# A change to a kernel

A Trainium2 kernel in raw Bass. Each change is traced through the code before it is run; then its result is given, and at the end why.

## The inputs

From the reference program:

~~~python
kernel_name = 'mk_vit_tower_cls_d2_tok_img1024_r4_7c70e9'
~~~

The reference program's inputs, by name, type and shape:

~~~text
x: float32 [32, 3, 96, 96]
cls_tok: float32 [1, 1, 256]
L0_tok_W: float32 [256, 768]
L0_tok_b: float32 [256]
L0_tok_cls_token: float32 [1, 1, 256]
L0_tok_pos_embed: float32 [1, 37, 256]
L0_attn_Wq: float32 [256, 256]
L0_attn_Wk: float32 [256, 256]
L0_attn_Wv: float32 [256, 256]
L0_attn_Wo: float32 [256, 256]
L0_ffn_w_gate: float32 [8, 256]
L0_ffn_w_in: float32 [8, 1024, 256]
L0_ffn_w_out: float32 [8, 256, 1024]
L1_attn_Wq: float32 [256, 256]
L1_attn_bq: float32 [256]
L1_attn_Wk: float32 [256, 256]
L1_attn_bk: float32 [256]
L1_attn_Wv: float32 [128, 256]
L1_attn_bv: float32 [128]
L1_attn_Wqv: float32 [512, 256]
L1_attn_bqv: float32 [512]
L1_attn_Ws: float32 [1, 48]
L1_attn_bs: float32 [1]
L1_attn_Wf: float32 [256, 256]
L1_attn_bf: float32 [256]
L1_attn_Wr1: float32 [512, 256]
L1_attn_br1: float32 [512]
L1_attn_Wr2: float32 [256, 512]
L1_attn_br2: float32 [256]
L1_attn_g1: float32 [256]
L1_attn_b1: float32 [256]
L1_attn_g2: float32 [256]
L1_attn_b2: float32 [256]
L1_ffn_W_fc: float32 [1024, 256]
L1_ffn_ln_w: float32 [1024]
L1_ffn_ln_b: float32 [1024]
L1_ffn_W_proj: float32 [256, 1024]
~~~

## The kernel

This version passes the check below. Parts that the changes do not touch are left out, as marked.

~~~python
from contextlib import ExitStack
import numpy as np
import concourse.bass as bass
from concourse import mybir
F32 = mybir.dt.float32
F32R = mybir.dt.float32r
BF16 = mybir.dt.bfloat16
ALU = mybir.AluOpType
ACT = mybir.ActivationFunctionType
AX = mybir.AxisListType.X
B, IMG, PATCH, CIN = 32, 96, 16, 3
D, H, HD, E, HID = 256, 16, 16, 8, 1024
S = (IMG // PATCH) ** 2 + 2
G = 3
R = G * S
T = -(-B // G)
LAST_SKIP = (G * T - B) * S
P = 128
NP = CIN * PATCH * PATCH // P
DC = D // P
HC = HID // P
RK = 8
QK = 32
HF = H // 2
VW = RK * HD
VE = VW + RK + 1
EPS = 1e-5
LOG_ZERO = -30000.0
# ... lines 29 to 35 stand in the diff
RW = BS + 1
A_P, A_QKV, A_O, A_END = np.cumsum([0, NP * D, DC * 3 * D, DC * D]).tolist()
W2 = VW + RK + H
C_QK, C_V, C_G, C_F, C_R1, C_R2, C_END = np.cumsum([0, DC * 2 * D, DC * W2, DC * E, DC * D, DC * 2 * D, 4 * D]).tolist()
CHUNK = C_END // E
PV_GROUPS = [(0, 3), (3, 3), (6, 3), (9, 3), (12, 2), (14, 2)]
GS = 12
MS = 11
def constants():
    c = np.zeros((P, CW), np.float32)
    c[:, CI:CI + P] = np.eye(P)
    p = np.arange(P)
    c[:, CH:CH + HF] = p[:, None] // HD == np.arange(HF)
    c[:, CB:CB + G] = np.where(p[:, None] // S == np.arange(G), 0.0, LOG_ZERO)
    c[:, CT:CT + E * E] = (np.arange(E)[None, :] < np.arange(E)[:, None]).astype(np.float32).ravel()
    inv = (np.float32(1.0) / np.float32(10000.0) ** (np.arange(0, HD, 2, dtype=np.float32) / np.float32(HD)))
    ang = (p % S).astype(np.float32)[:, None] * inv.astype(np.float32)[None, :]
# ... lines 53 to 59 stand in the diff
def since(eng, sem, value):
    if not isinstance(value, int) or value > 0:
        eng.wait_ge(sem, value)
def vit_tower(nc, x_tiles, consts, vectors, rows, w_a, w_c, wqv, w_in, w_out, fc, proj, lnw, out):
    with ExitStack() as ctx:
        def sb(name, shape, dt=F32):
            return ctx.enter_context(nc.sbuf_tensor(name, shape, dt))
        def sems(names):
            return [ctx.enter_context(nc.semaphore(n)) for n in names.split()]
        cst = sb("cst", [P, CW])
# ... lines 70 to 73 left out
        wa = sb("wa", [P, 2, A_END], F32R)
        wc = sb("wc", [P, 2, C_END], F32R)
        we_h = sb("we_h", [P, DC, E, D], F32R)
        we_l = sb("we_l", [P, DC, E, D], F32R)
        ebuf = sb("ebuf", [P, 2, HC * D])
# ... lines 79 to 82 left out
        k_exp = sb("k_exp", [P, 2, HF, R])
        q_exp = sb("q_exp", [P, 2, G, R + S])
        sc = sb("sc", [P, H, S])
# ... lines 86 to 94 left out
        x2 = sb("x2", [P, D])
        r2 = sb("r2", [P, D])
        x3 = sb("x3", [P, D])
# ... lines 98 to 100 left out
        cmask = sb("cmask", [P, HF * S], BF16)
        half = sb("half", [P, 1])
        ones = sb("ones", [P, P])
        small = sb("small", [P, 6 * 20])
        smax = sb("smax", [P, H])
        rinv0 = sb("rinv0", [P, H])
        gl = sb("gl", [P, 8, E])
        g8 = sb("g8", [P, 2, E, E])
        qvs = sb("qvs", [P, T, H])
        cb = sb("cb", [P, H])
        vtab = sb("vtab", [P, VW + RK])
# ... lines 112 to 118 stand in the diff
        qk_rows = raw[:, T * D:(T + 2) * D]
        r_rows = raw[:, (T + 2) * D:(T + 4) * D]
        ptf = pt[:].rearrange("p h r -> p (h r)")
        r32 = x_raw[:, 0:4 * R]
        y4 = x_raw[:, 4 * R:6 * R].rearrange("p (c r) -> p c r", c=DC)
        rh = xs[:, 0, 0:4 * R].rearrange("p (j r) -> p j r", j=4)
        rl = xs[:, 1, 0:4 * R].rearrange("p (j r) -> p j r", j=4)
# ... lines 126 to 136 stand in the diff
        score = ctx.enter_context(nc.psum_tensor("score", [P, 2, 512], F32))
        tb = [ctx.enter_context(nc.psum_tensor(f"tb{i}", [P, 512], F32)) for i in range(2)]
        bz = ctx.enter_context(nc.psum_tensor("bz", [P, 512], F32))
        bk2 = lambda i: score[:, i, :]
        cst_in, vec_in, row_in, wp_in, wqkv_in, wo_in, wc_in, wqv_in, x_in, expert_in, fc_in, lnw_in, stored = sems(
            "cst_in vec_in row_in wp_in wqkv_in wo_in wc_in wqv_in x_in expert_in fc_in lnw_in stored")
        init, table, wa_hi, wa_lo, wc_split, x_split, prep, prep_mm = sems(
            "init table wa_hi wa_lo wc_split x_split prep prep_mm")
        patch_mm, embedded, qkv_mm, roped_parts, roped, v0_ready, qkT_mm = sems(
            "patch_mm embedded qkv_mm roped_parts roped v0_ready qkT_mm")
        q_ready, k_ready, s_mm, s_max, shifted, exps, pt_mm, pt_even, pt_odd = sems(
            "q_ready k_ready s_mm s_max shifted exps pt_mm pt_even pt_odd")
        pv0_mm, rinv0_ready, o_ready, wo_mm, res0 = sems("pv0_mm rinv0_ready o_ready wo_mm res0")
        combined, we_hi, we_lo = sems("combined we_hi we_lo")
        gate_mm, gate_step, gate_exp, moe_mm, moe_scaled, moe_acc = sems(
            "gate_mm gate_step gate_exp moe_mm moe_scaled moe_acc")
        qk1_mm, v1_mm, qk1_out, qkT1_mm, v1_ready, v1_moved, pv1_mm, pv1_out, mix_step, mix_exp, x1_kept = sems(
# ... lines 154 to 161 stand in the diff
            return dict(stat=stat, rstd=rstd, normed=normed, at=small[:, at * 20:(at + 1) * 20])
        def turn_place(name):
            mm, hi, lo = sems(f"{name}_mm {name}_hi {name}_lo")
            return dict(mm=mm, hi=hi, lo=lo)
        nA, n1, n2, n3, n4 = (norm_place(f"norm{i}", i) for i in range(5))
        nD = norm_place("normD", 5)
        tA, tO, t1, t2, t3, t4, tD = (turn_place(n) for n in ("xT", "oT", "c1T", "c2T", "attT", "c3T", "dT"))
        aff2, aff4 = sems("aff2 aff4")
        dve_passed, gp_passed = sems("dve_passed gp_passed")
        block = ctx.enter_context(nc.Block())
        @block.sync
        def _(sp):
            sp.dma_start(x_raw[:], x_tiles[0]).then_inc(x_in, 16)
            sp.dma_start(raw[:, A_P:A_QKV], w_a[:, A_P:A_QKV]).then_inc(wp_in, 16)
            sp.dma_start(row[:], rows).then_inc(row_in, 16)
            sp.dma_start(cst[:], consts).then_inc(cst_in, 16)
            sp.dma_start(raw[:, A_QKV:A_O], w_a[:, A_QKV:A_O]).then_inc(wqkv_in, 16)
            sp.dma_start(raw[:, A_O:A_END], w_a[:, A_O:A_END]).then_inc(wo_in, 16)
            sp.dma_start(vec[:], vectors).then_inc(vec_in, 16)
            sp.dma_start(ptf[:, 0:4 * D], wqv).then_inc(wqv_in, 16)
            def load_expert(e):
                sp.dma_start(ebuf[:, 0, :], w_in[e]).then_inc(expert_in, 16)
                sp.dma_start(ebuf[:, 1, :], w_out[e]).then_inc(expert_in, 16)
            def load_x(t):
                sp.wait_ge(x_split, 2 * t)
                sp.dma_start(x_raw[:], x_tiles[t]).then_inc(x_in, 16)
            load_expert(0)
            sp.wait_ge(wa_hi, 3)
            sp.wait_ge(wa_lo, 3)
            sp.dma_start(raw[:], w_c).then_inc(wc_in, 16)
            load_x(1)
            with sp.Fori(1, E) as t:
                load_x(t + 1)
                sp.wait_ge(combined, t)
                load_expert(t)
            load_x(E + 1)
            load_x(E + 2)
# ... lines 199 to 206 stand in the diff
            sp.wait_ge(done, T)
            sp.dma_start(out[B * S - (R - LAST_SKIP):B * S, :], h[LAST_SKIP:R, T - 1, :]).then_inc(stored, 16)
            sp.wait_ge(stored, 16 * T)
        @block.gpsimd
        def _(gp):
            gp.memset(half[:], -0.5).then_inc(init, 1)
            gp.memset(ones[:], 1.0).then_inc(init, 1)
            gp.memset(q_exp[:], 0.0).then_inc(init, 1)
            gp.memset(v0[:], 1.0).then_inc(init, 1)
            gp.memset(v1[:], 1.0).then_inc(init, 1)
            def split_x(t):
# ... lines 218 to 222 left out
                gp.tensor_tensor(xs[:, 1, :], x_raw[:], xs[:, 0, :].bitcast(F32), ALU.subtract).then_inc(x_split, 1)
            def rstd(n, t, sem=None):
                gp.wait_ge(n["stat"], 3 * t + 3)
                gp.tensor_tensor(n["at"][0:R, 9:10], n["at"][0:R, 8:9], half[0:R], ALU.pow).then_inc(n["rstd"], 1)
            def a_step(t, split=True):
# ... lines 228 to 232 left out
                gp.tensor_tensor(rq[0:R], rc[0:R], rs[0:R], ALU.add).then_inc(roped, 1)
# ... lines 234 to 237 left out
            def a_step_wc(t):
# ... lines 239 to 242 left out
                gp.tensor_tensor(wc[:, 1, part], raw[:, part], wc[:, 0, part].bitcast(F32), ALU.subtract).then_inc(wc_split, 1)
# ... lines 244 to 248 left out
            def c1_add(t, experts):
                for e in experts:
# ... lines 251 to 255 left out
                    gp.tensor_tensor(h[0:R, t, :], h[0:R, t, :], scaled[0:R, e % 4, :], ALU.add).then_inc(moe_acc, 1)
            def c2_keep(t):
                gp.wait_ge(n2["normed"], t + 1)
                stand(gp, gp_passed)
                gp.tensor_tensor(x1b[0:R, t, :], x1[0:R], row[0:R, BF:BF + D], ALU.add).then_inc(x1_kept, 1)
            def c3_h(t):
                gp.wait_ge(n4["normed"], t + 1)
                gp.tensor_tensor(r2[0:R], r2[0:R], row[0:R, BR2:BR2 + D], ALU.add).then_inc(h_r2, 1)
                gp.wait_ge(h_r2, 2 * t + 1)
                stand(gp, gp_passed)
                gp.tensor_tensor(h[0:R, t, :], h[0:R, t, :], r2[0:R], ALU.add).then_inc(h_r2, 1)
# ... lines 267 to 279 left out
                if on[4]:
                    c3_h(i - 4)
                if on[1]:
                    c1_add(i - 1, range(4, E))
            for i in range(5):
                c_step(i, 0, i)
            with gp.Fori(5, T) as i:
                c_step(i, 0, 4)
            for i in range(T, T + 4):
                c_step(i, i - T + 1, 4)
# ... lines 290 to 296 stand in the diff
            gp.wait_ge(bw_ready, 1)
            def d_step(i, first, last):
                on = [first <= k <= last for k in range(3)]
                if on[0]:
                    rstd(nD, i)
                if on[1]:
                    d2(i - 1)
            for i in range(3):
                d_step(i, 0, i)
            with gp.Fori(3, T) as i:
# ... lines 307 to 309 left out
        def _(act):
            for i, (a, b, s) in enumerate(((A_P, A_QKV, wp_in), (A_QKV, A_O, wqkv_in), (A_O, A_END, wo_in))):
                act.wait_ge(s, 16)
                act.activation(wa[:, 0, a:b], raw[:, a:b], ACT.Copy).then_inc(wa_hi, 1)
            def turn_hi(tp, xh, src, t, free=None):
# ... lines 315 to 317 left out
                act.activation(xh[:], src, ACT.Copy).then_inc(tp["hi"], 1)
            def two(x):
                return x.rearrange("p (c r) -> p c r", c=DC)
            def affine_hi(tp, aff, y, xh, src, g, b, t, free):
                act.wait_ge(tp["mm"], t + 1)
                since(act, tp["lo"], t)
                for c in range(DC):
                    act.activation(y[:, c, :], src[:, c, :], ACT.Identity, bias=vec[:, b + c:b + c + 1],
                                   scale=vec[:, g + c:g + c + 1]).then_inc(aff, 1)
                act.wait_ge(aff, 2 * t + 2)
                since(act, *free)
                act.activation(xh[:], y[:], ACT.Copy).then_inc(tp["hi"], 1)
            def a1_x(t):
                turn_hi(tA, xth[0], two(bk[0][:, 256:256 + 2 * R]), t, (qkv_mm, t))
            def a1_v(t):
                act.wait_ge(qkv_mm, t + 1)
                since(act, pv0_mm, t)
                act.activation(v0[0:R, :, 0:HD], bk[2][0:R, 0:D].rearrange("p (h d) -> p h d", h=H),
                               ACT.Copy).then_inc(v0_ready, 1)
            def a1_q(t):
                act.wait_ge(qkT_mm, t + 1)
                since(act, s_mm, t)
                for f in range(2):
                    act.activation(qd(f),
                                   bk[2][:, f * R:(f + 1) * R].rearrange("p (b s) -> p b s", b=G),
                                   ACT.Copy).then_inc(q_ready, 1)
            def qd(f):
                return q_exp[:, f, :, 0:S]
            def softmax_exp(n):
                act.wait_ge(shifted, 2 * n + 2)
                since(act, pt_mm, 4 * n)
                for b in range(G):
                    act.activation(p_exp[0:R, :, b * S:(b + 1) * S], sc[0:R], ACT.Exp,
                                   bias=cst[0:R, CB + b:CB + b + 1], scale=SCALE).then_inc(exps, 1)
            def pt_out(n, free, groups):
                for g in groups:
# ... lines 354 to 356 left out
                    act.activation(pt[0:R, 4 * g:4 * g + 4, :], tb[g % 2][0:R, 0:4 * R].rearrange("p (h r) -> p h r", h=4),
                                   ACT.Copy).then_inc(pt_odd if g % 2 else pt_even, 1)
            def a2_o(t):
                turn_hi(tO, xth[1], two(bk2(1)[:, 0:2 * R]), t, (wo_mm, t))
            def expert_hi(e):
                act.wait_ge(combined, e + 1)
                act.activation(we_h[:, :, e, :], bz[:].rearrange("p (m n) -> p m n", m=DC), ACT.Copy).then_inc(we_hi, 1)
# ... lines 364 to 391 left out
            def c2_x(t):
                affine_hi(t2, aff2, y2, xth[1], two(tb[0][:, 0:2 * R]), G1, B1, t, (v1_mm, t))
            def c2_rows(t):
                act.wait_ge(qk1_mm, t + 1)
                since(act, qkT1_mm, t)
                act.activation(qk_rows[0:R], tb[1][0:R, :], ACT.Copy).then_inc(qk1_out, 1)
            def c3_rows(t):
                act.wait_ge(wr1_mm, t + 1)
                since(act, r1T_mm, t)
                act.activation(r_rows[0:R], bz[0:R, :], ACT.Copy).then_inc(wr1_out, 1)
            def c2_q(t):
                act.wait_ge(qkT1_mm, t + 1)
                for f in range(2):
                    act.activation(qd(f), tb[0][:, f * R:(f + 1) * R].rearrange("p (b s) -> p b s", b=G),
# ... lines 406 to 411 left out
            def c2_pv(t, groups):
                for g in groups:
# ... lines 414 to 417 left out
                    act.activation(o1[0:R, h0:h0 + k, :],
                                   score[0:R, g % 2, 0:k * VE].rearrange("p (h d) -> p h d", h=k), ACT.Copy).then_inc(pv1_out, 1)
# ... lines 420 to 422 left out
            def c3_att(t):
                turn_hi(t3, xth[2], two(bz[:, 0:2 * R]), t, (wr1_mm, t))
            def c3_x(t):
                affine_hi(t4, aff4, y4, xth[2], two(bz[:, 0:2 * R]), G2, B2, t, (wf_mm, t + 1))
            def c3_relu(t):
                act.wait_ge(r1T_mm, t + 1)
                since(act, relu_lo, t)
                for j in range(4):
                    act.activation(r32[:, j * R:(j + 1) * R], bz[:, j * R:(j + 1) * R], ACT.Relu,
                                   bias=vec[:, BR1 + j:BR1 + j + 1]).then_inc(relu_32, 1)
            def c1_scale(t, pairs):
                for p in pairs:
                    act.wait_ge(moe_mm, 4 * t + p + 1)
                    act.wait_ge(gate_step, GS * t + GS)
                    for e in (2 * p, 2 * p + 1):
                        since(act, moe_acc, E * t + e - 3)
                        act.activation(scaled[0:R, e % 4, :], bk[1 + p % 2][0:R, (e % 2) * D:(e % 2 + 1) * D], ACT.Copy,
                                       scale=gl[0:R, 7, e:e + 1]).then_inc(moe_scaled, 1)
# ... lines 441 to 471 left out
                if on[2]:
                    softmax_exp(i - 2 + T)
                if on[1]:
                    c1_scale(i - 1, (3,))
                if on[0]:
                    c1_x(i)
            for i in range(5):
                c_step(i, 0, i)
            with act.Fori(5, T) as i:
# ... lines 481 to 493 stand in the diff
                    act.wait_ge(gT_mm, 2 * t + q + 1)
                    if q == 0:
                        since(act, proj_mm, t)
                    act.activation(gth[:, 4 * q:4 * q + 4, :], score[:, q, 0:4 * R].rearrange("p (c r) -> p c r", c=4),
                                   ACT.Copy).then_inc(gT_hi, 1)
            def d_step(i, first, last):
                on = [first <= k <= last for k in range(3)]
                if on[2]:
                    d2_hi(i - 2)
# ... lines 503 to 513 left out
        def _(dve):
            V = nc.vector
            def moments(*places):
# ... lines 517 to 523 left out
                for n, src, dst, t, free in places:
                    dve.wait_ge(n["stat"], 3 * t + 2)
                    V.tensor_scalar(n["at"][0:R, 8:9], n["at"][0:R, 7:8], EPS, None, ALU.add).then_inc(n["stat"], 1)
            def normed(*places):
                for n, src, dst, t, free in places:
                    dve.wait_ge(n["rstd"], t + 1)
                    since(dve, *free)
                    V.tensor_scalar(dst, src, n["at"][0:R, 6:7], n["at"][0:R, 9:10], ALU.subtract, ALU.mult).then_inc(n["normed"], 1)
# ... lines 532 to 536 left out
            def turn_lo(tp, xh, xl, src, t):
                dve.wait_ge(tp["hi"], t + 1)
                V.tensor_tensor(xl[:], src, xh[:].bitcast(F32), ALU.subtract).then_inc(tp["lo"], 1)
            def affine_lo(tp, y, xh, xl, t):
                dve.wait_ge(tp["hi"], t + 1)
                V.tensor_tensor(xl[:], y[:], xh[:].bitcast(F32), ALU.subtract).then_inc(tp["lo"], 1)
            dve.wait_ge(init, 5)
            dve.wait_ge(row_in, 16)
            V.tensor_tensor(row[0:R, TOK:TOK + D], row[0:R, TOK:TOK + D], row[0:R, POS:POS + D], ALU.add).then_inc(table, 1)
            for i, (a, b) in enumerate(((A_P, A_QKV), (A_QKV, A_O), (A_O, A_END))):
                dve.wait_ge(wa_hi, i + 1)
# ... lines 548 to 554 stand in the diff
                dve.wait_ge(embedded, t + 1)
                norms((nA, h[0:R, t, :], xn[0:R], t, (tA["mm"], t)))
            def a1_x(t):
                turn_lo(tA, xth[0], xtl[0], two(bk[0][:, 256:256 + 2 * R]), t)
            def a1_rope(t):
                dve.wait_ge(qkv_mm, t + 1)
                since(dve, roped, t)
                qk = bk[1][0:R, :].rearrange("p (h d) -> p h d", d=HD)
                cos = cst[0:R, CC:CC + HD].unsqueeze(1).broadcast_to([R, 2 * H, HD])
                V.tensor_tensor(rc[0:R].rearrange("p (h d) -> p h d", d=HD), qk, cos, ALU.mult).then_inc(roped_parts, 1)
                for i in range(2):
                    a, b = i * HD // 2, (1 - i) * HD // 2
                    sin = cst[0:R, CS + a:CS + a + HD // 2].unsqueeze(1).broadcast_to([R, 2 * H, HD // 2])
                    V.tensor_tensor(rs[0:R].rearrange("p (h d) -> p h d", d=HD)[:, :, a:a + HD // 2],
                                    qk[:, :, b:b + HD // 2], sin, ALU.mult).then_inc(roped_parts, 1)
            def a1_k(t):
                dve.wait_ge(qkT_mm, t + 1)
                since(dve, s_mm, t)
                for f in range(2):
                    kT = bk[1][:, f * R:(1 + f) * R].unsqueeze(1).broadcast_to([P, HF, R])
                    V.tensor_tensor(k_exp[:, f], kT, hmask, ALU.mult).then_inc(k_ready, 1)
            def softmax_shift(n):
                dve.wait_ge(s_mm, n + 1)
                s = score[0:R, :, 0:HF * S].rearrange("p f (h j) -> p f h j", j=S)
# ... lines 579 to 581 left out
                for f in range(2):
                    V.tensor_tensor(sc[0:R, f * HF:(f + 1) * HF, :], s[:, f],
                                    smax[0:R, f * HF:(f + 1) * HF].unsqueeze(2).broadcast_to([R, HF, S]),
                                    ALU.subtract).then_inc(shifted, 1)
            def pt_out(n, free):
                for g in (1, 3):
# ... lines 588 to 590 left out
                    V.tensor_copy(pt[0:R, 4 * g:4 * g + 4, :],
                                  tb[1][0:R, 0:4 * R].rearrange("p (h r) -> p h r", h=4)).then_inc(pt_odd, 1)
            def a2_o(t):
                dve.wait_ge(pv0_mm, t + 1)
                o = score[0:R, 0, 0:H * (HD + 1)].rearrange("p (h d) -> p h d", h=H)
# ... lines 596 to 598 left out
                V.tensor_tensor(att[0:R].rearrange("p (h d) -> p h d", h=H), o[:, :, 0:HD],
                                rinv0[0:R].unsqueeze(2).broadcast_to([R, H, HD]), ALU.mult).then_inc(o_ready, 1)
            def a2_lo(t):
                turn_lo(tO, xth[1], xtl[1], two(bk2(1)[:, 0:2 * R]), t)
            def a2_res(t):
                dve.wait_ge(wo_mm, t + 1)
                V.tensor_tensor(h[0:R, t, :], bk2(1)[0:R, 256:512], h[0:R, t, :], ALU.add).then_inc(res0, 1)
            def expert_lo(e):
                dve.wait_ge(we_hi, e + 1)
                V.tensor_tensor(we_l[:, :, e, :], bz[:].rearrange("p (m n) -> p m n", m=DC),
                                we_h[:, :, e, :].bitcast(F32), ALU.subtract).then_inc(we_lo, 1)
# ... lines 610 to 618 left out
            for c in range(DC):
                V.tensor_tensor(tmp[:, c * VW:(c + 1) * VW].rearrange("p (r d) -> p r d", r=RK),
                                wv[:, c, 0:VW].rearrange("p (r d) -> p r d", r=RK), wso.broadcast_to([P, RK, HD]),
                                ALU.mult).then_inc(table, 1)
            V.tensor_tensor(tmp[:, 2 * VW:3 * VW].rearrange("p (r d) -> p r d", r=RK),
                            row[:, BV:BV + VW].rearrange("p (r d) -> p r d", r=RK), wso.broadcast_to([P, RK, HD]),
                            ALU.mult).then_inc(table, 1)
            dve.wait_ge(table, 6)
            V.tensor_reduce(wv[:, :, VW:VW + RK], tmp[:, 0:2 * VW].rearrange("p (c r d) -> p c r d", c=DC, r=RK),
                            AX, ALU.add).then_inc(prep, 1)
            V.tensor_reduce(vtab[:, VW:VW + RK], tmp[:, 2 * VW:3 * VW].rearrange("p (r d) -> p r d", r=RK),
                            AX, ALU.add).then_inc(prep, 1)
            V.tensor_copy(vtab[:, 0:VW], row[:, BV:BV + VW]).then_inc(prep, 1)
            bl = tmp[:, 3 * VW:3 * VW + 4]
            V.tensor_scalar(bl, cst[:, CK:CK + 4], vec[:, WSQ:WSQ + 1], float(QK) ** -0.5, ALU.mult, ALU.mult).then_inc(table, 1)
            dve.wait_ge(table, 7)
            for c in range(4):
                V.tensor_scalar(tmp[:, 3 * VW + 4 + 4 * c:3 * VW + 8 + 4 * c], bl, vec[:, BQV + c:BQV + c + 1], None,
                                ALU.mult).then_inc(table, 1)
            dve.wait_ge(prep_mm, 1)
            V.tensor_copy(wv[:, :, VW + RK:W2], bz[:, 0:2 * H].rearrange("p (c h) -> p c h", c=DC)).then_inc(prep, 1)
            V.tensor_scalar(cb[:], bz[:, 2 * H:3 * H], row[:, BS:BS + 1], None, ALU.add).then_inc(prep, 1)
# ... lines 641 to 668 left out
            def place3(t):
                dve.wait_ge(n2["normed"], t + 1)
                return n3, x1[0:R], x2[0:R], t, (t2["mm"], t)
            def place4(t):
# ... lines 673 to 675 left out
                V.tensor_tensor(r2[0:R], bz[0:R, 256:512], x1b[0:R, t, :], ALU.add).then_inc(r2_ready, 1)
                dve.wait_ge(r2_ready, t + 1)
                return n4, r2[0:R], x3[0:R], t, (t4["mm"], t)
            def c1_x(t):
                turn_lo(t1, xth[0], xtl[0], two(bk[0][:, 0:2 * R]), t)
            def c2_v_move(t):
                dve.wait_ge(v1_ready, 2 * t + 2)
                since(dve, pv1_mm, 6 * t)
                V.tensor_copy(v1[0:R, 0:VE - 1], v1_next[0:R]).then_inc(v1_moved, 1)
            def gate(t, k):
# ... lines 686 to 688 left out
                before = cst[0:R, CT:CT + E * E].rearrange("p (a b) -> p a b", a=E)
# ... lines 690 to 698 left out
                elif k == 2:
                    ins = V.tensor_scalar(g[:, 2, :], g[:, 0, :], g[:, 1, 0:1], None, ALU.subtract)
# ... lines 701 to 704 left out
                elif k == 5:
                    ins = V.tensor_tensor(g8[0:R, 1], g8[0:R, 1], before, ALU.mult)
                elif k == 6:
                    ins = V.tensor_tensor(g8[0:R, 0], g8[0:R, 0], g8[0:R, 1], ALU.add)
                elif k == 7:
                    ins = V.tensor_reduce(g[:, 4, :], g8[0:R, 0], AX, ALU.add)
                elif k == 8:
                    dve.wait_ge(gate_exp, t + 1)
                    ins = V.scalar_tensor_tensor(g[:, 5, :], g[:, 4, :], 1.5, g[:, 3, :], ALU.is_lt, ALU.mult)
                elif k == 9:
                    ins = V.tensor_reduce(g[:, 6, 0:1], g[:, 5, :], AX, ALU.add)
                elif k == 10:
                    ins = V.reciprocal(g[:, 6, 1:2], g[:, 6, 0:1])
                else:
                    ins = V.tensor_scalar(g[:, 7, :], g[:, 5, :], g[:, 6, 1:2], None, ALU.mult)
# ... lines 720 to 722 left out
            def c2_k(t, halves):
                dve.wait_ge(qkT1_mm, t + 1)
                for f in halves:
                    kT = tb[1][:, f * R:(1 + f) * R].unsqueeze(1).broadcast_to([P, HF, R])
                    V.scalar_tensor_tensor(k_exp[:, f], kT, vec[:, BK + f:BK + f + 1], hmask,
                                           ALU.add, ALU.mult).then_inc(k_ready, 1)
            def c2_v(t):
                dve.wait_ge(v1_mm, t + 1)
                since(dve, v1_moved, t)
                V.tensor_tensor(v1_next[0:R], tb[0][0:R, 2 * R:2 * R + VE - 1], vtab[0:R], ALU.add).then_inc(v1_ready, 1)
                V.tensor_tensor(qvs[0:R, t, :], tb[0][0:R, 2 * R + VE - 1:2 * R + W2], cb[0:R], ALU.add).then_inc(v1_ready, 1)
            def mix(t, k):
# ... lines 735 to 740 left out
                rden, top, rsum = (mr[0:R, i] for i in range(3))
# ... lines 742 to 747 left out
                elif k == 1:
                    ins = V.tensor_tensor(c, o1[0:R, :, VW:VW + RK], over(rden), ALU.mult)
                elif k == 2:
                    dve.wait_ge(v1_ready, 2 * t + 2)
                    ins = V.tensor_tensor(c, c, over(qvs[0:R, t, :]), ALU.add)
                elif k == 3:
                    ins = V.tensor_reduce(top, c, AX, ALU.max)
                elif k == 4:
                    ins = V.tensor_tensor(c, c, over(top), ALU.subtract)
                elif k == 5:
                    dve.wait_ge(mix_exp, t + 1)
                    ins = V.tensor_reduce(top, ex, AX, ALU.add)
                elif k == 6:
                    ins = V.reciprocal(rsum, top)
                elif k == 7:
                    ins = V.tensor_tensor(rsum, rsum, rden, ALU.mult)
                elif k == 8:
                    ins = V.tensor_tensor(w, ex, over(rsum), ALU.mult)
                elif k == 9:
                    ins = V.tensor_tensor(o, o, w.unsqueeze(3).broadcast_to([R, H, RK, HD]), ALU.mult)
                else:
# ... lines 769 to 771 left out
                    ins = V.tensor_reduce(att[0:R].rearrange("p (h d) -> p h d", h=H), o.rearrange("p h r d -> p h d r"),
                                          AX, ALU.add)
                ins.then_inc(mix_step, 1)
            def c3_att(t):
                turn_lo(t3, xth[2], xtl[2], two(bz[:, 0:2 * R]), t)
            def c3_x(t):
                affine_lo(t4, y4, xth[2], xtl[2], t)
            def c3_relu(t):
# ... lines 780 to 783 left out
                V.tensor_tensor(rl[:], r32.rearrange("p (j r) -> p j r", j=4), rh[:].bitcast(F32), ALU.subtract).then_inc(relu_lo, 1)
            def c3_res(t):
                dve.wait_ge(wr2_mm, t + 1)
                dve.wait_ge(h_r2, 2 * t + 2)
                V.tensor_tensor(h[0:R, t, :], bz[0:R, 0:D], h[0:R, t, :], ALU.add).then_inc(res1, 1)
# ... lines 789 to 836 left out
            for i in range(2):
                V.tensor_reduce(th[:, i:i + 1], ebuf[:, i, :], AX, ALU.add, apply_absolute_value=True).then_inc(tern, 1)
            dve.wait_ge(tern_mm, 1)
            V.tensor_scalar(th[:, 2:4], tb[0][:, 0:2], 0.5 / (D * HID), 0.5e-6, ALU.mult, ALU.add).then_inc(tern, 1)
            dve.wait_ge(tern, 3)
            V.tensor_scalar(th[:, 4:6], th[:, 2:4], -1.0, None, ALU.mult).then_inc(tern, 1)
            dve.wait_ge(tern, 4)
            dve.wait_ge(wo_mm, T)
            for i in range(2):
                V.tensor_scalar(wa[:, i, 0:HC * D], ebuf[:, i, :], th[:, 4 + i:5 + i], None, ALU.is_lt).then_inc(tern, 1)
            dve.wait_ge(tern, 6)
            for i in range(2):
                V.scalar_tensor_tensor(wa[:, i, 0:HC * D], ebuf[:, i, :], th[:, 2 + i:3 + i],
                                       wa[:, i, 0:HC * D].bitcast(F32), ALU.is_gt, ALU.subtract).then_inc(tern, 1)
# ... lines 851 to 857 left out
                dve.wait_ge(res1, t + 1)
                norms((nD, h[0:R, t, :], xn[0:R], t, (tD["mm"], t) if not isinstance(t, int) or t else (t1["mm"], T)))
            def d1_x(t):
                turn_lo(tD, xth[0], xtl[0], two(bk[0][:, 0:2 * R]), t)
            def d2_norm(t):
                st = mx[0:R, 0, 0:12]
                for q in range(2):
                    dve.wait_ge(gelu, 2 * t + q + 1)
                    V.bn_stats(st[:, 6 * q:6 * q + 6], gel[0:R, q * 512:(q + 1) * 512]).then_inc(g_stat, 1)
                dve.wait_ge(g_stat, 4 * t + 2)
# ... lines 868 to 876 stand in the diff
                    V.tensor_tensor(gtl[:, 4 * q:4 * q + 4, :], score[:, q, 0:4 * R].rearrange("p (c r) -> p c r", c=4),
# ... lines 878 to 892 stand in the diff
                    d2_lo(i - 2)
                if on[0]:
                    d1_norm(i)
                if on[1]:
                    d2_norm(i - 1)
                if on[2]:
                    d2_out(i - 2)
                if on[0]:
                    d1_x(i)
            for i in range(3):
# ... lines 903 to 908 left out
        def _(pe):
            def mm3(dst, lh, ll, rh_, rl_, first, last):
                pe.matmul(dst, lh, rh_, start=first, stop=False)
                pe.matmul(dst, lh, rl_, start=False, stop=False)
                return pe.matmul(dst, ll, rh_, start=False, stop=last)
            def product(dst, xh, xl, w, at, width, cols):
                a, b = cols
                for c in range(DC):
                    o = at + c * width
                    last = mm3(dst, xh[:, c, :], xl[:, c, :], w[:, 0, o + a:o + b], w[:, 1, o + a:o + b], c == 0, c == DC - 1)
                return last
            def turned(dst, x):
                for c in range(DC):
                    last = pe.transpose(dst[:, c * R:(c + 1) * R], x[0:R, c * P:(c + 1) * P], cst[0:R, CI:CI + R])
# ... lines 923 to 926 left out
            def a1_patch(t):
                pe.wait_ge(x_split, 2 * t + 2)
                since(pe, tA["lo"], t)
                for c in range(NP):
                    last = mm3(bk[0][0:R, 0:D], xs[:, 0, c * R:(c + 1) * R], xs[:, 1, c * R:(c + 1) * R],
                               wa[:, 0, A_P + c * D:A_P + (c + 1) * D], wa[:, 1, A_P + c * D:A_P + (c + 1) * D],
# ... lines 933 to 936 left out
            def a1_qkv(t):
# ... lines 938 to 940 left out
                product(bk[1][0:R, :], xth[0], xtl[0], wa, A_QKV, 3 * D, (0, 2 * D))
                product(bk[2][0:R, 0:D], xth[0], xtl[0], wa, A_QKV, 3 * D, (2 * D, 3 * D)).then_inc(qkv_mm, 1)
# ... lines 943 to 947 left out
            def scores(n, causal):
                pe.wait_ge(q_ready, 2 * n + 2)
                pe.wait_ge(k_ready, 2 * n + 2)
                for f in range(2):
                    dst = score[0:R, f, 0:HF * S]
                    if causal:
                        pe.matmul(dst, idb[0:R, 0:R], cmask[0:R], start=True, stop=False)
                    for b in range(G):
                        last = pe.matmul(dst, q_exp[:, f].rearrange("p b x -> p (b x)")[:, b * R:(b + 1) * R],
                                         k_exp[:, f, :, b * S:(b + 1) * S], start=(not causal and b == 0), stop=(b == G - 1))
                last.then_inc(s_mm, 1)
            def turn_p(n):
                pe.wait_ge(exps, 3 * n + 3)
                for g in range(4):
# ... lines 962 to 965 left out
                    for i in range(4):
                        last = pe.transpose(tb[g % 2][0:R, i * R:(i + 1) * R], p_exp[0:R, 4 * g + i, :], cst[0:R, CI:CI + R])
                    last.then_inc(pt_mm, 1)
            def a2_pv(t):
# ... lines 970 to 972 left out
                for i in range(H):
                    last = pe.matmul(score[0:R, 0, i * (HD + 1):(i + 1) * (HD + 1)], pt[0:R, i, :], v0[0:R, i, :],
# ... lines 975 to 978 left out
            def a2_wo(t):
                pe.wait_ge(tO["lo"], t + 1)
                product(bk2(1)[0:R, 256:512], xth[1], xtl[1], wa, A_O, D, (0, D)).then_inc(wo_mm, 1)
            def combine(e, m):
# ... lines 983 to 985 left out
                for c in range(HC):
                    last = pe.matmul(bz[:, m * D:(m + 1) * D], ebuf[:, 0, c * D + m * P:c * D + (m + 1) * P],
                                     ebuf[:, 1, c * D:(c + 1) * D], start=(c == 0), stop=(c == HC - 1))
# ... lines 989 to 992 left out
            pe.wait_ge(table, 3)
# ... lines 994 to 999 left out
            pe.wait_ge(table, 11)
            tmp = p_exp[:].rearrange("p h r -> p (h r)")
            for c in range(4):
                for m in range(DC):
                    pe.matmul(bz[:, m * H + 4 * c:m * H + 4 * c + 4], ptf[:, c * D + m * P:c * D + (m + 1) * P],
                              tmp[:, 3 * VW:3 * VW + 4], start=True, stop=True)
                last = pe.matmul(bz[:, 2 * H + 4 * c:2 * H + 4 * c + 4], ones[:],
# ... lines 1007 to 1038 left out
            def c1_moe(t, pairs):
                for p in pairs:
                    since(pe, moe_scaled, E * t + 2 * (p - 1))
                    for c in range(DC):
                        last = mm3(bk[1 + p % 2][0:R, :], xth[0][:, c, :], xtl[0][:, c, :],
                                   we_h[:, c, 2 * p:2 * p + 2, :].rearrange("p e d -> p (e d)"),
                                   we_l[:, c, 2 * p:2 * p + 2, :].rearrange("p e d -> p (e d)"), c == 0, c == DC - 1)
                    last.then_inc(moe_mm, 1)
            def c2_x(t):
                since(pe, pt_even, 2 * (t + T))
                since(pe, pt_odd, 2 * (t + T))
                turn(t2, tb[0][:, 0:2 * R], x2, n3["normed"], t)
            def c2_qkv(t):
                pe.wait_ge(t2["lo"], t + 1)
                product(tb[1][0:R, :], xth[1], xtl[1], wc, C_QK, 2 * D, (0, 2 * D)).then_inc(qk1_mm, 1)
                product(tb[0][0:R, 2 * R:2 * R + W2], xth[1], xtl[1], wc, C_V, W2, (0, W2)).then_inc(v1_mm, 1)
            def c2_qkT(t):
                pe.wait_ge(qk1_out, t + 1)
                pe.wait_ge(v1_ready, 2 * t + 2)
                turned(tb[0][:, 0:2 * R], qk_rows[:, 0:D])
                turned(tb[1][:, 0:2 * R], qk_rows[:, D:2 * D]).then_inc(qkT1_mm, 1)
            def c2_pv(t, groups):
# ... lines 1061 to 1063 left out
                for g in groups:
# ... lines 1065 to 1067 left out
                    for i in range(k):
                        last = pe.matmul(score[0:R, g % 2, i * VE:(i + 1) * VE], pt[0:R, h0 + i, :], v1[0:R, :],
                                         start=True, stop=True)
                    last.then_inc(pv1_mm, 1)
            def c3_att(t):
                since(pe, res1, t)
                pe.wait_ge(mix_step, MS * t + MS)
                turned(bz[:, 0:2 * R], att).then_inc(t3["mm"], 1)
            def c3_wf(t):
                pe.wait_ge(t3["lo"], t + 1)
                product(bz[0:R, 256:512], xth[2], xtl[2], wc, C_F, D, (0, D)).then_inc(wf_mm, 1)
            def c3_x(t):
                turn(t4, bz[:, 0:2 * R], x3, n4["normed"], t)
            def c3_r1(t):
                pe.wait_ge(t4["lo"], t + 1)
                product(bz[0:R, :], xth[2], xtl[2], wc, C_R1, 2 * D, (0, 2 * D)).then_inc(wr1_mm, 1)
            def c3_r1T(t):
                pe.wait_ge(wr1_out, t + 1)
                turned(bz[:, 0:2 * R], r_rows[:, 0:D])
                turned(bz[:, 2 * R:4 * R], r_rows[:, D:2 * D]).then_inc(r1T_mm, 1)
            def c3_r2(t):
                pe.wait_ge(relu_lo, t + 1)
                for j in range(4):
                    o = C_R2 + j * D
                    last = mm3(bz[0:R, 0:D], rh[:, j, :], rl[:, j, :], wc[:, 0, o:o + D], wc[:, 1, o:o + D], j == 0, j == 3)
# ... lines 1093 to 1137 left out
            pe.wait_ge(tern, 2)
            pe.wait_ge(pt_even, 2 * T)
            pe.matmul(tb[0][:, 0:2], ones[:], th[:, 0:2], start=True, stop=True).then_inc(tern_mm, 1)
            pe.wait_ge(tern, 3)
            for i in range(1, 5):
                c_step(i, 0, i)
            with pe.Fori(5, T) as i:
                c_step(i, 0, 4)
            for i in range(T, T + 4):
                c_step(i, i - T + 1, 4)
            pe.wait_ge(tern, 9)
# ... lines 1149 to 1154 stand in the diff
                pe.wait_ge(tD["lo"], t + 1)
                since(pe, gelu, 2 * t)
                for q in range(2):
                    for c in range(DC):
                        w = fct[:, c, q * 512:(q + 1) * 512]
                        pe.matmul(bk[1 + q][0:R, :], xth[0][:, c, :], w, start=(c == 0), stop=False)
# ... lines 1161 to 1179 stand in the diff
                if on[2]:
                    d2_turn(i - 2)
                if on[1]:
                    d1_fc(i - 1)
                if on[2]:
                    d2_proj(i - 2)
                if on[0]:
                    d1_x(i)
            for i in range(3):
                d_step(i, 0, i)
# ... lines 1190 to 1193 left out
def lay_out(i):
    f = np.float32
    a = {k: np.asarray(v) for k, v in i.items()}
# ... lines 1197 to 1202 left out
    xt = np.zeros((T, P, NP, G, S), f)
# ... lines 1204 to 1206 left out
    rows = np.zeros((P, RW), f)
    tok = np.concatenate([a["cls_tok"].reshape(1, D), a["L0_tok_cls_token"].reshape(1, D),
                          np.broadcast_to(a["L0_tok_b"], (S - 2, D))], 0)
    pos = np.concatenate([np.zeros((1, D), f), a["L0_tok_pos_embed"].reshape(S - 1, D)], 0)
    rows[:R, TOK:TOK + D] = np.tile(tok, (G, 1))
    rows[:R, POS:POS + D] = np.tile(pos, (G, 1))
# ... lines 1213 to 1215 left out
    vectors = np.concatenate(
        [column(a["L1_attn_g1"], 2), column(a["L1_attn_b1"], 2), column(a["L1_attn_g2"], 2), column(a["L1_attn_b2"], 2),
         column(a["L1_attn_bq"], 2), column(a["L1_attn_bk"], 2), column(a["L1_attn_br1"], 4), column(a["L1_ffn_ln_b"], HC),
         column(a["L1_attn_bqv"], 4), np.tile(ws[:QK], 4)[:, None]], 1)
    w_a = np.concatenate(
        [chunks(a["L0_tok_W"].T, NP), chunks(np.concatenate([a["L0_attn_Wq"].T, a["L0_attn_Wk"].T, a["L0_attn_Wv"].T], 1), DC),
         chunks(a["L0_attn_Wo"].T, DC)], 1)
    wv = np.concatenate([a["L1_attn_Wv"].T, np.zeros((D, W2 - VW), f)], 1)
    w_c = np.concatenate(
        [chunks(np.concatenate([a["L1_attn_Wq"].T, a["L1_attn_Wk"].T], 1), DC), chunks(wv, DC), chunks(a["L0_ffn_w_gate"].T, DC),
         chunks(a["L1_attn_Wf"].T, DC), chunks(a["L1_attn_Wr1"].T, DC), chunks(a["L1_attn_Wr2"].T, 4)], 1)
    return {
        "x_tiles": xt.reshape(T, P, NP * R), "consts": constants(), "vectors": vectors, "rows": rows,
        "w_a": w_a, "w_c": w_c, "wqv": chunks(a["L1_attn_Wqv"], 4),
        "w_in": a["L0_ffn_w_in"].reshape(E, P, HC * D), "w_out": a["L0_ffn_w_out"].transpose(0, 2, 1).reshape(E, P, HC * D),
        "fc": chunks(a["L1_ffn_W_fc"].T, DC), "proj": chunks(a["L1_ffn_W_proj"].T, HC),
        "lnw": np.broadcast_to(a["L1_ffn_ln_w"], (R, HID)),
    }
def kernel(**inputs):
# ... lines 1235 to 1237 left out
    arrays = {f"in_{k}": np.ascontiguousarray(v) for k, v in lay_out(inputs).items()}
    args = [nc.dram_tensor(k, v.shape, mybir.dt.from_np(v.dtype), kind="ExternalInput").ap() for k, v in arrays.items()]
    out = nc.dram_tensor("out_0", (B * S, D), F32, kind="ExternalOutput").ap()
    vit_tower(nc, *args, out)
    r = run(nc, [arrays], core_ids=[0])
    return r.results[0]["out_0"].reshape(B, S, D)
~~~

## The check

Each version is built for the chip and then run in the instruction-level simulator with its race detector on. The run must end, and the outputs must be finite and agree with the reference within bounds. A version can fail by a data race, a semaphore race, a deadlock, NaN or inf, wrong values, a read of memory that it has not written, or a refusal by the build. The simulator fills memory that was never written with NaN and refuses most reads of bytes that still belong to an earlier tile. The race detector takes semaphore waits and drains, with what follows from them, as order. Queue order serves between TensorE's matmuls and transposes, except in the row-tile case below; on another engine it does not order a compute instruction's write after an earlier compute instruction's read, whatever the distance. It also counts as data races, when nothing orders them, two engines on one PSUM bank and 32-partition quadrant, reads included; two matmuls from different row tiles of one tiling mode into one bank and quadrant; and two Pool instructions in which different Q7 cores both read or both write the same 16 partitions, the cores being counted from each operand's start partition. A wait on an engine's compute instruction covers its earlier compute instructions. Most reads of SBUF or PSUM bytes last written under another tensor's name are refused, padding included.

## Change 1, to the kernel above

~~~diff
--- before.py
+++ after.py
@@ -29,7 +29,8 @@
 MASKED = -1e30
 SCALE = HD ** -0.5
 CI, CH, CB, CT, CC, CS, CK, CM = np.cumsum([0, P, HF, G, E * E, HD, HD, 4]).tolist()
-CW = CM + HF * S
+CE = CM + HF * S
+CW = CE + 2
 G1, B1, G2, B2, BQ, BK, BR1, LNB, BQV, WSQ = np.cumsum([0, 2, 2, 2, 2, 2, 2, 4, HC, 4]).tolist()
 VC = WSQ + 1
 TOK, POS, BV, BF, BR2, WSO, BS = np.cumsum([0, D, D, VW, D, D, HD]).tolist()
@@ -53,7 +54,8 @@
     c[:, CC:CC + HD] = np.concatenate([np.cos(ang), np.cos(ang)], 1)
     c[:, CS:CS + HD] = np.concatenate([-np.sin(ang), np.sin(ang)], 1)
     c[:, CK:CK + 4] = p[:, None] // QK == np.arange(4)
-    c[:, CM:] = np.tile(np.where(np.arange(S)[None, :] > (p % S)[:, None], MASKED, 0.0), (1, HF))
+    c[:, CE:CW] = (0.0, EPS)
+    c[:, CM:CE] = np.tile(np.where(np.arange(S)[None, :] > (p % S)[:, None], MASKED, 0.0), (1, HF))
     return c
 def stand(eng, passed):
     eng.sem_inc(passed, 1)
@@ -112,7 +114,7 @@
         mx = sb("mx", [P, 3, H * RK])
         mr = sb("mr", [P, 3, H])
         th = sb("th", [P, 6])
-        grs = sb("grs", [P, T, 2])
+        lnw_r = sb("lnw_r", [P, HC], F32R)
         o1f = o1[:].rearrange("p h d -> p (h d)")
         rc, rs, rq = (o1f[:, i * 2 * D:(i + 1) * 2 * D] for i in range(3))
         x1b = raw[:, 0:T * D].rearrange("p (t d) -> p t d", t=T)
@@ -126,11 +128,16 @@
         fct = wa[:, 0, 0:DC * HID].rearrange("p (c n) -> p c n", c=DC)
         projt = wa[:, 1, 0:HC * D].rearrange("p (c n) -> p c n", c=HC)
         gel = ebuf[:, 0, 0:HID]
-        gw = ebuf[:, 1, 0:HID]
-        bw = ebuf[:, 0, HID:HID + D]
+        lnwc, lnwc_l = (vtab[:, i * HC:(i + 1) * HC] for i in range(2))
+        lnwc_h = lnw_r[:]
+        pw_h = ([wa[:, 0, HC * D + c * D:HC * D + (c + 1) * D] for c in range(6)]
+                + [wa[:, 1, HC * D + c * D:HC * D + (c + 1) * D] for c in range(2)])
+        pw_l = we_h[:, 1].rearrange("p e d -> p (e d)").rearrange("p (c n) -> p c n", c=HC)
+        bw = x2
+        ncs = x3
         gth = we_h[:, 0].rearrange("p e d -> p (e d)")[:, 0:HC * R].rearrange("p (c r) -> p c r", c=HC)
-        gtl = we_h[:, 1].rearrange("p e d -> p (e d)")[:, 0:HC * R].rearrange("p (c r) -> p c r", c=HC)
-        lnwt = k_exp[:].rearrange("p f h r -> p (f h r)")[:, 0:HID]
+        gtl = we_h[:, 0].rearrange("p e d -> p (e d)")[:, HC * R:2 * HC * R].rearrange("p (c r) -> p c r", c=HC)
+        gst = qvs
         ident = cst[:, CI:CI + P]
         hmask = cst[:, CH:CH + HF].unsqueeze(2).broadcast_to([P, HF, R])
         bk = [ctx.enter_context(nc.psum_tensor(f"bank{i}", [P, 512], F32)) for i in range(3)]
@@ -154,8 +161,8 @@
             "qk1_mm v1_mm qk1_out qkT1_mm v1_ready v1_moved pv1_mm pv1_out mix_step mix_exp x1_kept")
         wf_mm, r2_ready, h_r2, wr1_mm, wr1_out, r1T_mm, relu_hi, relu_32, relu_lo, wr2_mm, res1 = sems(
             "wf_mm r2_ready h_r2 wr1_mm wr1_out r1T_mm relu_hi relu_32 relu_lo wr2_mm res1")
-        tern, tern_mm, fc_mm, gelu, g_stat, g_rstd, gw_ready, gT_mm, gT_hi, gT_lo, bw_ready = sems(
-            "tern tern_mm fc_mm gelu g_stat g_rstd gw_ready gT_mm gT_hi gT_lo bw_ready")
+        tern, tern_mm, fc_mm, gelu, g_stat, g_rstd, gT_mm, gT_hi, gT_lo, bw_ready, lnw_split, pw_ready, centred = sems(
+            "tern tern_mm fc_mm gelu g_stat g_rstd gT_mm gT_hi gT_lo bw_ready lnw_split pw_ready centred")
         proj_mm, hb_ready, done = sems("proj_mm hb_ready done")
         def norm_place(name, at):
             stat, rstd, normed = sems(f"{name}_stat {name}_rstd {name}_normed")
@@ -199,8 +206,8 @@
             sp.wait_ge(combined, E)
             sp.dma_start(ebuf[:, 0, :], fc).then_inc(fc_in, 16)
             sp.dma_start(ebuf[:, 1, :], proj).then_inc(fc_in, 16)
-            sp.wait_ge(s_mm, 2 * T)
-            sp.dma_start(lnwt[0:R], lnw).then_inc(lnw_in, 16)
+            sp.wait_ge(v1_ready, 2 * T)
+            sp.dma_start(lnwc, lnw[0:1, :].rearrange("o (c p) -> p (o c)", p=P), allow_slow_non_contiguous=True).then_inc(lnw_in, 16)
             with sp.Fori(0, T - 1) as t:
                 sp.wait_ge(done, t + 1)
                 sp.dma_start(out[bass.ds(t * R, R), :], h[0:R, t, :]).then_inc(stored, 16)
@@ -290,7 +297,7 @@
             def d2(t):
                 gp.wait_ge(g_stat, 4 * t + 4)
                 stand(gp, gp_passed)
-                gp.tensor_tensor(grs[0:R, t, 1:2], grs[0:R, t, 0:1], half[0:R], ALU.pow).then_inc(g_rstd, 1)
+                gp.tensor_tensor(gst[0:R, t, 2:3], gst[0:R, t, 1:2], half[0:R], ALU.pow).then_inc(g_rstd, 1)
                 gp.wait_ge(nD["normed"], t + 1)
                 stand(gp, gp_passed)
                 gp.tensor_tensor(h[0:R, t, :], h[0:R, t, :], bw[0:R], ALU.add).then_inc(hb_ready, 1)
@@ -481,13 +488,20 @@
                 c_step(i, 0, 4)
             for i in range(T, T + 4):
                 c_step(i, i - T + 1, 4)
+            act.wait_ge(lnw_in, 16)
+            act.activation(lnwc_h, lnwc, ACT.Copy).then_inc(lnw_split, 1)
+            act.wait_ge(lnw_split, 2)
+            for c in range(HC):
+                act.activation(pw_h[c], projt[:, c, :].bitcast(F32), ACT.Copy, scale=lnwc_h[:, c:c + 1].bitcast(F32)).then_inc(pw_ready, 1)
+                act.activation(pw_l[:, c, :], projt[:, c, :].bitcast(F32), ACT.Copy, scale=lnwc_l[:, c:c + 1]).then_inc(pw_ready, 1)
             def d1(t):
                 turn_hi(tD, xth[0], two(bk[0][:, 0:2 * R]), t, (fc_mm, 2 * t))
             def d1_gelu(t):
                 for q in range(2):
                     act.wait_ge(fc_mm, 2 * t + q + 1)
                     if q == 0:
-                        since(act, gw_ready, t)
+                        since(act, gT_mm, 2 * t)
+                        since(act, g_stat, 4 * t)
                     act.activation(gel[0:R, q * 512:(q + 1) * 512], bk[1 + q][0:R, :], ACT.Gelu).then_inc(gelu, 1)
             def d2_hi(t):
                 for q in range(2):
@@ -548,7 +562,7 @@
                 V.tensor_tensor(wa[:, 1, a:b], raw[:, a:b], wa[:, 0, a:b].bitcast(F32), ALU.subtract).then_inc(wa_lo, 1)
             dve.wait_ge(cst_in, 16)
             V.tensor_copy(idb[:], ident).then_inc(table, 1)
-            V.tensor_copy(cmask[:], cst[:, CM:CW]).then_inc(table, 1)
+            V.tensor_copy(cmask[:], cst[:, CM:CE]).then_inc(table, 1)
             def a1_embed(t):
                 dve.wait_ge(patch_mm, t + 1)
                 V.tensor_tensor(h[0:R, t, :], bk[0][0:R, 0:D], row[0:R, TOK:TOK + D], ALU.add).then_inc(embedded, 1)
@@ -868,9 +882,7 @@
                 stand(dve, dve_passed)
                 V.bn_aggr(mr[0:R, 0, 0:2], st).then_inc(g_stat, 1)
                 dve.wait_ge(g_stat, 4 * t + 3)
-                V.tensor_scalar(grs[0:R, t, 0:1], mr[0:R, 0, 1:2], EPS, None, ALU.add).then_inc(g_stat, 1)
-                since(dve, gT_mm, 2 * t)
-                V.scalar_tensor_tensor(gw[0:R], gel[0:R], mr[0:R, 0, 0:1], lnwt[0:R], ALU.subtract, ALU.mult).then_inc(gw_ready, 1)
+                V.tensor_tensor(gst[0:R, t, 0:2], mr[0:R, 0, 0:2], cst[0:R, CE:CE + 2], ALU.add).then_inc(g_stat, 1)
             def d2_lo(t):
                 for q in range(2):
                     dve.wait_ge(gT_hi, 2 * t + q + 1)
@@ -878,15 +890,21 @@
                                     gth[:, 4 * q:4 * q + 4, :].bitcast(F32), ALU.subtract).then_inc(gT_lo, 1)
             def d2_out(t):
                 dve.wait_ge(proj_mm, t + 1)
+                V.scalar_tensor_tensor(r2[0:R], ncs[0:R], gst[0:R, t, 0:1], tb[0][0:R, 0:D], ALU.mult, ALU.add).then_inc(centred, 1)
+                dve.wait_ge(centred, t + 1)
                 dve.wait_ge(hb_ready, t + 1)
                 dve.wait_ge(g_rstd, t + 1)
-                V.scalar_tensor_tensor(h[0:R, t, :], tb[0][0:R, 0:D], grs[0:R, t, 1:2], h[0:R, t, :],
+                V.scalar_tensor_tensor(h[0:R, t, :], r2[0:R], gst[0:R, t, 2:3], h[0:R, t, :],
                                        ALU.mult, ALU.add).then_inc(done, 1)
+            dve.wait_ge(lnw_split, 1)
+            V.tensor_tensor(lnwc_l, lnwc, lnwc_h.bitcast(F32), ALU.subtract).then_inc(lnw_split, 1)
             dve.wait_ge(pv1_mm, 6 * T)
             V.tensor_copy(pt[:, 0:HC, :], vec[:, LNB:LNB + HC].unsqueeze(2).broadcast_to([P, HC, R])).then_inc(tern, 1)
             dve.wait_ge(tern_mm, 2)
             V.tensor_copy(bw[0:R], tb[1][0:R, 0:D]).then_inc(bw_ready, 1)
-            dve.wait_ge(lnw_in, 16)
+            dve.wait_ge(tern_mm, 3)
+            V.tensor_scalar(ncs[0:R], bz[0:R, 0:D], -1.0, None, ALU.mult).then_inc(bw_ready, 1)
+            dve.wait_ge(bw_ready, 2)
             def d_step(i, first, last):
                 on = [first <= k <= last for k in range(3)]
                 if on[2]:
@@ -1149,6 +1167,11 @@
             for c in range(HC):
                 last = pe.matmul(tb[1][0:R, 0:D], pt[:, c, :], projt[:, c, :].bitcast(F32), start=(c == 0), stop=(c == HC - 1))
             last.then_inc(tern_mm, 1)
+            pe.wait_ge(pw_ready, 2 * HC)
+            for c in range(HC):
+                pe.matmul(bz[0:R, 0:D], ones[:, 0:R], pw_h[c].bitcast(F32), start=(c == 0), stop=False)
+                last = pe.matmul(bz[0:R, 0:D], ones[:, 0:R], pw_l[:, c, :].bitcast(F32), start=False, stop=(c == HC - 1))
+            last.then_inc(tern_mm, 1)
             def d1_x(t):
                 turn(tD, bk[0][:, 0:2 * R], xn, nD["normed"], t)
             def d1_fc(t):
@@ -1161,19 +1184,18 @@
                         last = pe.matmul(bk[1 + q][0:R, :], xtl[0][:, c, :], w, start=False, stop=(c == DC - 1))
                     last.then_inc(fc_mm, 1)
             def d2_turn(t):
-                pe.wait_ge(gw_ready, t + 1)
+                pe.wait_ge(gelu, 2 * t + 2)
                 since(pe, gT_lo, 2 * t)
                 for q in range(2):
                     for c in range(4):
                         k = 4 * q + c
-                        last = pe.transpose(score[:, q, c * R:(c + 1) * R], gw[0:R, k * P:(k + 1) * P], cst[0:R, CI:CI + R])
+                        last = pe.transpose(score[:, q, c * R:(c + 1) * R], gel[0:R, k * P:(k + 1) * P], cst[0:R, CI:CI + R])
                     last.then_inc(gT_mm, 1)
             def d2_proj(t):
                 pe.wait_ge(gT_lo, 2 * t + 2)
                 since(pe, done, t)
                 for c in range(HC):
-                    pe.matmul(tb[0][0:R, 0:D], gth[:, c, :], projt[:, c, :], start=(c == 0), stop=False)
-                    last = pe.matmul(tb[0][0:R, 0:D], gtl[:, c, :], projt[:, c, :], start=False, stop=(c == HC - 1))
+                    last = mm3(tb[0][0:R, 0:D], gth[:, c, :], gtl[:, c, :], pw_h[c], pw_l[:, c, :], c == 0, c == HC - 1)
                 last.then_inc(proj_mm, 1)
             def d_step(i, first, last):
                 on = [first <= k <= last for k in range(3)]
~~~

### Trace

1. Hunks in order.
- Constants: `CE = CM + HF * S`, `CW = CE + 2`; `cst` grows by two columns holding (0, EPS).
- Tensors: `grs` goes; `lnw_r` [P, 8] F32R arrives.
- Views: `lnwc`, `lnwc_l` in `vtab`; `pw_h` in `wa`; `pw_l` in `we_h[:, 1]`; `bw` in `x2`; `ncs` in `x3`; `gtl` moves into `we_h[:, 0]`; `gst` is `qvs`.
- Semaphores: `gw_ready` goes; `lnw_split`, `pw_ready`, `centred` arrive.
- sync: the lnw load waits on `v1_ready` and is a transposing pattern into `lnwc`.
- gpsimd: rstd goes to `gst` column 2.
- scalar: split of lnw, 16 scaled copies, new waits before gelu.
- vector: `cmask` range, mean and variance add, new `d2_out`, `lnwc_l`, `ncs`.
- tensor: column sums into `bz`, transposes of `gel`, `mm3` projection.

2. Sizes. A_END = 1536 + 1536 + 512 = 3584. `pw_h` 0 to 5 fill `wa[:, 0, 2048:3584]`, ending exactly at the edge; 6 and 7 fill `wa[:, 1, 2048:2560]`. `fct` and `projt` each use only 0:2048, so nothing overlaps. S = 38, R = 114, HC*R = 912, so `gth` is 0:912 and `gtl` 912:1824 of 2048. `pw_l` takes all 2048 of `we_h[:, 1]`. `vtab` has 136 columns and 16 are used. The unpacking has 13 names on both sides. `cmask[:]` takes `CM:CE`, still HF*S columns. SBUF growth is negligible.

3. Does the lnw load overwrite `vtab` too early? Its late readers are `c2_v(t)`, first `tensor_tensor`, followed by `.then_inc(v1_ready, 1)`, two per t. `sp.wait_ge(v1_ready, 2 * T)` needs all 22, so the last read is over. The source pattern gives `lnwc[p, c] = lnw[c*128 + p]`, shape [128, 8], in line with chunk c of the projection and the transposed chunk k. The last dimension steps by 128 elements: slow under the Trainium skill's DMA rules, one descriptor per element, but 1024 descriptors are far below its limit. The keyword `allow_slow_non_contiguous=True` is taken as the builder's own opt-in.

4. The lnw split. Scalar waits `lnw_in` 16, writes `lnwc_h`, raising `lnw_split` to 1. Vector waits 1, writes `lnwc_l`, raising it to 2. Scalar waits 2, which covers its own write as well. The second increment cannot precede the first, so no wait can be met by the wrong one.

5. Do the scaled copies read `projt` before it is ternary? The last write is the `is_gt` pass, after `tern` 6 on Vector. Vector's `lnwc_l` comes later in the same stream, and a wait on it covers earlier ones. Do they overwrite weights in use? `wa` 2048:3584 held QKV and Wo pieces, last read by `a2_wo`; Vector waits `wo_mm` T before the ternary pass. `we_h[:, 1]` was last read by `c1_moe`, whose `moe_mm` Scalar waits for in `c1_scale`. Closed. The writes are F32R outputs, so `mm3` gets matching F32R operands; the column sums bitcast both halves to F32 beside F32 `ones`.

6. Can PE write `bz` while another engine reads it? `pe.wait_ge(pw_ready, 2 * HC)` needs all 16 increments. They stand behind `lnw_split` 2, which stands behind Vector's printed stream up to that point, and Scalar's `c_step` calls precede them. Vector's `c_step` calls are in left-out lines. Independently, Vector's last `c3_res` read raises `res1`, but that alone is not awaited here. The `lnw_split` chain supplies the order if those calls come first. They must: `lnw_in` needs `v1_ready` 2T from `c2_v`, and the following `dve.wait_ge(pv1_mm, 6 * T)` needs all c steps.

7. A cycle in this preamble? Scalar needs Vector's `lnwc_l`, issued before the pt copy. PE needs `tern` 9, then `pw_ready` 16. Vector waits `tern_mm` 2, writes `bw`, waits 3, writes `ncs`, waits `bw_ready` 2. Each points backwards. gpsimd waits `bw_ready` 1, which only the `bw` copy can reach first. `x2` and `x3` were read by PE transposes, ended before `tern_mm` 2.

8. The `gel` buffer now feeds Vector and PE. `d1_gelu(t)` waits `gT_mm` 2t and `g_stat` 4t. For t = 1: two transpose groups of tile 0 and all four stat steps. For t = 10: 20 and 40. Both readers are done. PE in step i runs `d2_turn(i-2)` first, needing gelu of step i-1; Scalar's gelu(i-1) then needs that turn. No circle. For t = 0, `score` was last read by Vector and Scalar in c steps; PE is past `pw_ready` 16, covering both.

9. `gst` reuses `qvs`. Vector's mix reads of `qvs` are followed by `mix_step`, awaited by PE in `c3_att`; Vector later waits `tern_mm` 2. The write-after-read is ordered. `mr` is read by the new add only, which takes `g_stat` to 4t+4; the next `bn_aggr` follows a wait for 4(t+1)+2, so the read is over. `bn_stats` of t+1 follows the 4t+3 wait on the aggregation.

10. Is the read of `gst[0:R, t, 0:1]` ordered after its write? `d2_out(t)` waits only `proj_mm`, and the turn no longer depends on Vector statistics. The Trainium skill says a per-partition scalar written by one Vector instruction is read stale by the very next one without a wait between them. For t = 0, step 2: `d2_norm(1)` precedes `d2_out(0)` and waits `g_stat` 6, beyond 4. A middle t = 5 waits 26, beyond 24. The last t = 10, step 12, has no `d2_norm`. Step 11 ran `d2_norm(10)` and then `d2_out(9)`, with `dve.wait_ge(centred, t + 1)` at value 10. That increment belongs to an instruction issued after the `gst` write of t = 10, so the wait covers it. Closed on every trip.

11. `r2` and `tb[0]` reuse. `d2_out(t)` overwrites `r2`, read at t-1 by the add raising `done` to t. PE's `d2_proj(t)` waits `done` t before raising `proj_mm` to t+1, so the chain holds. At t = 0, gpsimd's last `r2` read is covered by `h_r2` in `c3_res`; Vector's norm read by x3's transpose. The read-after-write has `centred`, and `gst` column 2 has `g_rstd`. Only `tb[0]` is PSUM, one input, legal.

12. `gth` and `gtl` reuse. `d2_hi` waits `proj_mm` t; `d2_lo` follows `gT_hi`, so it also comes after the last projection. `gtl` no longer touches `we_h[:, 1]`, where `pw_l` must last.

13. Values. proj is ±1 or 0, so `pw_h` is exact and `pw_l` keeps the remainder. `mm3` gives g·(lnw·W); `ones` gives column sums; `ncs` is their negative. `r2` = product − mean·colsum, then times rstd, plus h: the same expression as before. The dropped lo·lo term is tiny and a GELU mean is moderate, so cancellation is mild. Column CE+1 adds EPS to the variance and CE adds 0 to the mean.

14. Weighing. No fault was found. The riskiest new access is the scalar read of `gst` column 0 at the last tile, closed by `dve.wait_ge(centred, t + 1)` of the tile before. The remainder is builder acceptance of the transposing load and tolerance. The forecast is a pass.

Verdict before the run: it passes the check (chance of passing: 85 in 100).

### Result

The version passed the check.

## Why change 1 passed

A near version failed with a data race:

~~~text
PsumBankConflict: PSUM bank conflict (core 0): DVE READ(tb1) and the earlier PE WRITE(tb1) both use PSUM bank 6, partitions 0-31, and nothing orders them: the earlier instruction is PE instruction #2403 and engine DVE is only synchronized with PE instructions through #2393.
Prior Instruction I-4610 :  PE Matmult out=[dt.float32@tb1_set+256:[[512, 114], [1, 256]]] in=[dt.float32@we_h_set+3072:[[4096, 128], [1, 256]], dt.float32@ones_set:[[128, 128], [1, 114]]] start_tensor_calc=False stop_tensor_calc=False tile_size=(128, 128) tile_position=(0, 0) 
[cut]
~~~

From that version to this one:

~~~diff
--- before.py
+++ after.py
@@ -904,5 +904,5 @@
             V.tensor_copy(bw[0:R], tb[1][0:R, 0:D]).then_inc(bw_ready, 1)
             dve.wait_ge(tern_mm, 3)
-            V.tensor_scalar(ncs[0:R], tb[1][0:R, D:2 * D], -1.0, None, ALU.mult).then_inc(bw_ready, 1)
+            V.tensor_scalar(ncs[0:R], bz[0:R, 0:D], -1.0, None, ALU.mult).then_inc(bw_ready, 1)
             dve.wait_ge(bw_ready, 2)
             def d_step(i, first, last):
@@ -1170,6 +1170,6 @@
             pe.wait_ge(pw_ready, 2 * HC)
             for c in range(HC):
-                pe.matmul(tb[1][0:R, D:2 * D], ones[:, 0:R], pw_h[c].bitcast(F32), start=(c == 0), stop=False)
-                last = pe.matmul(tb[1][0:R, D:2 * D], ones[:, 0:R], pw_l[:, c, :].bitcast(F32), start=False, stop=(c == HC - 1))
+                pe.matmul(bz[0:R, 0:D], ones[:, 0:R], pw_h[c].bitcast(F32), start=(c == 0), stop=False)
+                last = pe.matmul(bz[0:R, 0:D], ones[:, 0:R], pw_l[:, c, :].bitcast(F32), start=False, stop=(c == HC - 1))
             last.then_inc(tern_mm, 1)
             def d1_x(t):
~~~

The tight place is the new column sum. After the `bw` product raises `tern_mm` to 2, Vector may still be reading `tb[1][0:R, 0:D]` for `bw`. TensorE meanwhile waits only for `pe.wait_ge(pw_ready, 2 * HC)`, and those sixteen increments come from ScalarE. Nothing makes the sums wait for the `bw` copy. They are safe because they go to another bank: `pe.matmul(bz[0:R, 0:D], ones[:, 0:R], pw_h[c].bitcast(F32)`, with `ncs` read from `bz` after `tern_mm` 3.

The near version put the sums in `tb[1][0:R, D:2 * D]`: other columns, same bank and partitions. Its message names a PE write at `tb1_set+256`, with weights at `we_h_set+3072`. `pw_l` starts at 2048, so 3072 is chunk 4. If #2393 is the last `bw` matmul, chunk 4's low product is the tenth after it, #2403, as printed. The DVE read is likely the `bw` copy, since the `ncs` read waits for all the sums. The message and the check state the deciding rule: two engines on one bank and quadrant need order. The Trainium skill adds that disjoint columns still collide on the chip.

Earlier `bz` readers are ordered through Vector's and Scalar's streams, by `lnw_split` and `pw_ready`.

The trace in hindsight. The forecast was right. The trace covered the `bz` side in step 6 but never asked whether the sums could meet the `bw` read of `tb[1]`, the risk that the near version exposes.

Step 6 is false at "`pv1_mm, 6 * T` needs all c steps": that count needs only the last `c2_pv`, not `c3_res` of tile 10. `v1_ready` 2T does not need it either. The order still holds: the printed Vector text from `d1_x` to the first `d_step` loop has no `c_step`, and `d1_norm` waits for `res1`, so the c steps stand earlier.

Step 10 recounts correctly: 6 beyond 4, 26 beyond 24, then `centred` 10. The pass settles step 14's doubts about the load and the tolerance.

To carry over. When a new matmul group is added while another engine may still be reading an earlier product, compare PSUM banks and quadrants rather than columns, and look for a wait on that reader; if there is none, add one, or give the new group a bank or quadrant whose earlier readers are all ordered before it.
